# Attention-score phase: one-hot lookahead raised from two groups to three, with row-buffer release and the scalar engine's waits reordered

A Trainium2 kernel in raw Bass, reviewed for correctness before it was run.

## The reference

~~~python
import numpy as np
import jax
import jax.numpy as jnp
def _softmax(x, axis=-1):
    return jax.nn.softmax(x, axis=axis)
def _gelu(x):
    return jax.nn.gelu(x, approximate=True)
def _silu(x):
    return jax.nn.silu(x)
def _sigmoid(x):
    return jax.nn.sigmoid(x)
def _layernorm(x, axis=-1, eps=1e-05):
    m = jnp.mean(x, axis=axis, keepdims=True)
    v = jnp.var(x, axis=axis, keepdims=True)
    return (x - m) / jnp.sqrt(v + eps)
def _scatter_add(tgt, idx, src, axis=0):
    return tgt.at[idx].add(src)
def _segment_sum(src, seg, n):
    return jax.ops.segment_sum(src, seg, n)
kernel_name = 'mk_gnn_resnorm_d4_gnn_r8_589de8'
def setup_inputs(seed: int=0):
    np.random.seed(seed)
    _w = jnp.asarray
    def _rec_inputs():
        import jax
        import jax.numpy as jnp
        _gk = jax.random.key(seed)
        x = -0.000202 + 1 * jax.random.normal(jax.random.fold_in(_gk, 1), (6250, 128), jnp.float32)
        _s = jax.random.randint(jax.random.fold_in(_gk, 2), (100000,), 0, 6250, jnp.int32)
        _d = jax.random.randint(jax.random.fold_in(_gk, 3), (100000,), 0, 6250, jnp.int32)
        _loop = jnp.arange(6250, dtype=jnp.int32)
        src = jnp.concatenate([_s, _d, _loop])
        dst = jnp.concatenate([_d, _s, _loop])
        _o = jnp.argsort(dst, stable=True)
        src = src[_o]
        dst = dst[_o]
        edge_weight = jax.random.uniform(jax.random.fold_in(_gk, 13), (206250,), jnp.float32, 0.0, 0.999998)
        edge_weight1 = jax.random.uniform(jax.random.fold_in(_gk, 14), (206250, 1), jnp.float32, 0.0, 0.999998)
        return (x, src, dst, edge_weight, edge_weight1)
    x, src, dst, edge_weight, edge_weight1 = _rec_inputs()
    def _L0_gnn_setup():
        import jax, jax.numpy as jnp
        import numpy as np
        N = 6250
        E = 100000
        F = 128
        UNITS = 128
        ATT_UNITS = 128
        HEADS = 8
        def segment_softmax(scores, seg, num_segments):
            smax = jax.ops.segment_max(scores, seg, num_segments=num_segments)
            sexp = jnp.exp(scores - smax[seg])
            ssum = jax.ops.segment_sum(sexp, seg, num_segments=num_segments)
            return sexp / ssum[seg]
        key = jax.random.key(seed)
        ks = jax.random.split(key, 6)
        s = 1.0 / np.sqrt(F).astype(np.float32)
        return {'x': jax.random.normal(ks[0], (N, F), dtype=jnp.float32), 'edge_index': jax.random.randint(ks[1], (2, E), 0, N, dtype=jnp.int32), 'query_kernel': jax.random.normal(ks[2], (F, ATT_UNITS), dtype=jnp.float32) * s, 'query_bias': jnp.zeros((ATT_UNITS,), jnp.float32), 'key_kernel': jax.random.normal(ks[3], (F, ATT_UNITS), dtype=jnp.float32) * s, 'key_bias': jnp.zeros((ATT_UNITS,), jnp.float32), 'kernel': jax.random.normal(ks[4], (F, UNITS), dtype=jnp.float32) * s, 'bias': jnp.zeros((UNITS,), jnp.float32)}
    _L0_gnn_all = _L0_gnn_setup()
    _L0_gnn_in = {k: v for k, v in _L0_gnn_all.items() if k in ('query_kernel', 'query_bias', 'key_kernel', 'key_bias', 'kernel', 'bias')}
    del _L0_gnn_all
    def _L1_gnn_setup():
        import jax, jax.numpy as jnp
        import numpy as np
        N, E, C = (12500, 200000, 128)
        EPS = 1e-05
        def _bn(x, g, b):
            mu = jnp.mean(x, axis=0)
            var = jnp.mean((x - mu) ** 2, axis=0)
            return g * (x - mu) * jax.lax.rsqrt(var + EPS) + b
        key = jax.random.key(seed)
        ks = jax.random.split(key, 8)
        s = 1.0 / np.sqrt(C)
        return {'h': jax.random.normal(ks[0], (N, C), jnp.float32), 'src': jax.random.randint(ks[1], (E,), 0, N, jnp.int32), 'dst': jax.random.randint(ks[2], (E,), 0, N, jnp.int32), 'theta_w': jax.random.normal(ks[3], (C, C), jnp.float32) * s, 'phi_w': jax.random.normal(ks[4], (C, C), jnp.float32) * s, 'fc1_w': jax.random.normal(ks[5], (C, C), jnp.float32) * s, 'bn0_g': jnp.ones((C,), jnp.float32), 'bn0_b': jnp.zeros((C,), jnp.float32), 'bn1_g': jnp.ones((C,), jnp.float32), 'bn1_b': jnp.zeros((C,), jnp.float32)}
    _L1_gnn_all = _L1_gnn_setup()
    _L1_gnn_in = {k: v for k, v in _L1_gnn_all.items() if k in ('theta_w', 'phi_w', 'fc1_w', 'bn0_g', 'bn0_b', 'bn1_g', 'bn1_b')}
    del _L1_gnn_all
    def _L2_gnn_setup():
        import jax, jax.numpy as jnp
        import numpy as np
        N_NODES = 6250
        N_EDGES = 100000
        IN_DIM = 128
        HID_DIM = 128
        BN_EPS = 1e-05
        key = jax.random.key(seed)
        ks = jax.random.split(key, 7)
        x = jax.random.normal(ks[0], (N_NODES, IN_DIM), dtype=jnp.float32)
        edge_index = jax.random.randint(ks[1], (2, N_EDGES), 0, N_NODES, dtype=jnp.int32)
        edge_attr = jax.random.uniform(ks[2], (N_EDGES, 1), dtype=jnp.float32)
        W = jax.random.normal(ks[3], (IN_DIM, HID_DIM), dtype=jnp.float32) / np.sqrt(IN_DIM)
        b = jnp.zeros((HID_DIM,), dtype=jnp.float32)
        gamma = jnp.ones((HID_DIM,), dtype=jnp.float32)
        beta = jnp.zeros((HID_DIM,), dtype=jnp.float32)
        return {'x': x, 'edge_index': edge_index, 'edge_attr': edge_attr, 'W': W, 'b': b, 'gamma': gamma, 'beta': beta}
    _L2_gnn_all = _L2_gnn_setup()
    _L2_gnn_in = {k: v for k, v in _L2_gnn_all.items() if k in ('W', 'b', 'gamma', 'beta')}
    del _L2_gnn_all
    def _L3_gnn_setup():
        import jax, jax.numpy as jnp
        import numpy as np
        EPS = 0.0
        key = jax.random.key(seed)
        kx, ke, kw, k1, k2 = jax.random.split(key, 5)
        N, E, D, H = (12500, 75000, 128, 128)
        x = jax.random.normal(kx, (N, D), dtype=jnp.float32)
        edge_index = jax.random.randint(ke, (2, E), 0, N, dtype=jnp.int64)
        edge_weight = jax.random.uniform(kw, (E,), dtype=jnp.float32)
        W1 = jax.random.normal(k1, (D, H), dtype=jnp.float32) * (1.0 / np.sqrt(D))
        b1 = jnp.zeros((H,), dtype=jnp.float32)
        W2 = jax.random.normal(k2, (H, D), dtype=jnp.float32) * (1.0 / np.sqrt(H))
        b2 = jnp.zeros((D,), dtype=jnp.float32)
        return {'x': x, 'edge_index': edge_index, 'edge_weight': edge_weight, 'W1': W1, 'b1': b1, 'W2': W2, 'b2': b2}
    _L3_gnn_all = _L3_gnn_setup()
    _L3_gnn_in = {k: v for k, v in _L3_gnn_all.items() if k in ('W1', 'b1', 'W2', 'b2')}
    del _L3_gnn_all
    return {'x': x, 'src': src, 'dst': dst, 'edge_weight': edge_weight, 'edge_weight1': edge_weight1, 'L0_gnn_query_kernel': _L0_gnn_in['query_kernel'], 'L0_gnn_query_bias': _L0_gnn_in['query_bias'], 'L0_gnn_key_kernel': _L0_gnn_in['key_kernel'], 'L0_gnn_key_bias': _L0_gnn_in['key_bias'], 'L0_gnn_kernel': _L0_gnn_in['kernel'], 'L0_gnn_bias': _L0_gnn_in['bias'], 'L1_gnn_theta_w': _L1_gnn_in['theta_w'], 'L1_gnn_phi_w': _L1_gnn_in['phi_w'], 'L1_gnn_fc1_w': _L1_gnn_in['fc1_w'], 'L1_gnn_bn0_g': _L1_gnn_in['bn0_g'], 'L1_gnn_bn0_b': _L1_gnn_in['bn0_b'], 'L1_gnn_bn1_g': _L1_gnn_in['bn1_g'], 'L1_gnn_bn1_b': _L1_gnn_in['bn1_b'], 'L2_gnn_W': _L2_gnn_in['W'], 'L2_gnn_b': _L2_gnn_in['b'], 'L2_gnn_gamma': _L2_gnn_in['gamma'], 'L2_gnn_beta': _L2_gnn_in['beta'], 'L3_gnn_W1': _L3_gnn_in['W1'], 'L3_gnn_b1': _L3_gnn_in['b1'], 'L3_gnn_W2': _L3_gnn_in['W2'], 'L3_gnn_b2': _L3_gnn_in['b2']}
def reference(x, src, dst, edge_weight, edge_weight1, L0_gnn_query_kernel, L0_gnn_query_bias, L0_gnn_key_kernel, L0_gnn_key_bias, L0_gnn_kernel, L0_gnn_bias, L1_gnn_theta_w, L1_gnn_phi_w, L1_gnn_fc1_w, L1_gnn_bn0_g, L1_gnn_bn0_b, L1_gnn_bn1_g, L1_gnn_bn1_b, L2_gnn_W, L2_gnn_b, L2_gnn_gamma, L2_gnn_beta, L3_gnn_W1, L3_gnn_b1, L3_gnn_W2, L3_gnn_b2):
    import jax
    import jax.numpy as jnp
    def _L0_gnn_ref(x, edge_index, query_kernel, query_bias, key_kernel, key_bias, kernel, bias):
        import jax, jax.numpy as jnp
        import numpy as np
        N = 6250
        E = 100000
        F = 128
        UNITS = 128
        ATT_UNITS = 128
        HEADS = 8
        def segment_softmax(scores, seg, num_segments):
            smax = jax.ops.segment_max(scores, seg, num_segments=num_segments)
            sexp = jnp.exp(scores - smax[seg])
            ssum = jax.ops.segment_sum(sexp, seg, num_segments=num_segments)
            return sexp / ssum[seg]
        num_nodes = x.shape[0]
        loop = jnp.arange(num_nodes, dtype=edge_index.dtype)
        row = jnp.concatenate([edge_index[0], loop])
        col = jnp.concatenate([edge_index[1], loop])
        Q = jax.nn.relu(x @ query_kernel + query_bias)[row]
        K = jax.nn.relu(x @ key_kernel + key_bias)[col]
        V = (x @ kernel)[col]
        Qh = Q.reshape(-1, HEADS, ATT_UNITS // HEADS)
        Kh = K.reshape(-1, HEADS, ATT_UNITS // HEADS)
        att = jnp.sum(Qh * Kh, axis=-1)
        alpha = segment_softmax(att, row, num_nodes)
        Vh = V.reshape(-1, HEADS, UNITS // HEADS)
        msg = Vh * alpha[:, :, None]
        out = jax.ops.segment_sum(msg, row, num_segments=num_nodes)
        out = out.reshape(num_nodes, UNITS)
        out = out + bias
        return out
    def _L1_gnn_ref(h, src, dst, theta_w, phi_w, fc1_w, bn0_g, bn0_b, bn1_g, bn1_b):
        import jax, jax.numpy as jnp
        import numpy as np
        N, E, C = (12500, 200000, 128)
        EPS = 1e-05
        def _bn(x, g, b):
            mu = jnp.mean(x, axis=0)
            var = jnp.mean((x - mu) ** 2, axis=0)
            return g * (x - mu) * jax.lax.rsqrt(var + EPS) + b
        n = h.shape[0]
        x_src = h[src]
        x_dst = h[dst]
        e = (x_dst - x_src) @ theta_w.T + x_src @ phi_w.T
        e = jax.nn.relu(_bn(e, bn0_g, bn0_b))
        e = e @ fc1_w.T
        e = jax.nn.relu(_bn(e, bn1_g, bn1_b))
        agg = jax.ops.segment_sum(e, dst, num_segments=n)
        cnt = jax.ops.segment_sum(jnp.ones((e.shape[0],), e.dtype), dst, num_segments=n)
        x = agg / jnp.maximum(cnt, 1.0)[:, None]
        return jax.nn.relu(x + h)
    def _L2_gnn_ref(x, edge_index, edge_attr, W, b, gamma, beta):
        import jax, jax.numpy as jnp
        import numpy as np
        N_NODES = 6250
        N_EDGES = 100000
        IN_DIM = 128
        HID_DIM = 128
        BN_EPS = 1e-05
        n = x.shape[0]
        loop = jnp.arange(n, dtype=edge_index.dtype)
        src = jnp.concatenate([edge_index[0], loop])
        dst = jnp.concatenate([edge_index[1], loop])
        deg = jax.ops.segment_sum(jnp.ones_like(dst, dtype=x.dtype), dst, num_segments=n)
        dinv = jnp.where(deg > 0, jax.lax.rsqrt(deg), 0.0)
        norm = dinv[src] * dinv[dst]
        h = x @ W
        msg = h[src] * norm[:, None]
        agg = jax.ops.segment_sum(msg, dst, num_segments=n) + b
        y = jax.nn.relu(agg)
        mean = jnp.mean(y, axis=0)
        var = jnp.var(y, axis=0)
        return gamma * (y - mean) * jax.lax.rsqrt(var + BN_EPS) + beta
    def _L3_gnn_ref(x, edge_index, edge_weight, W1, b1, W2, b2):
        import jax, jax.numpy as jnp
        import numpy as np
        EPS = 0.0
        N = x.shape[0]
        src, dst = (edge_index[0], edge_index[1])
        msg = edge_weight[:, None] * x[src]
        agg = jax.ops.segment_sum(msg, dst, num_segments=N)
        out = (1.0 + EPS) * x + agg
        h = jax.nn.relu(out @ W1 + b1)
        return h @ W2 + b2
    edge_index = jnp.stack([src, dst])
    x = _layernorm(x + _L0_gnn_ref(x, edge_index, L0_gnn_query_kernel, L0_gnn_query_bias, L0_gnn_key_kernel, L0_gnn_key_bias, L0_gnn_kernel, L0_gnn_bias), axis=-1)
    x = _layernorm(x + _L1_gnn_ref(x, src, dst, L1_gnn_theta_w, L1_gnn_phi_w, L1_gnn_fc1_w, L1_gnn_bn0_g, L1_gnn_bn0_b, L1_gnn_bn1_g, L1_gnn_bn1_b), axis=-1)
    x = _layernorm(x + _L2_gnn_ref(x, edge_index, edge_weight1, L2_gnn_W, L2_gnn_b, L2_gnn_gamma, L2_gnn_beta), axis=-1)
    x = _layernorm(x + _L3_gnn_ref(x, edge_index, edge_weight, L3_gnn_W1, L3_gnn_b1, L3_gnn_W2, L3_gnn_b2), axis=-1)
    return x
_drawn_inputs = setup_inputs
def setup_inputs(seed=0):
    import zlib
    import numpy as np
    out = dict(_drawn_inputs(seed))
    spreads = {'L0_gnn_query_bias': (0.0, 0.1),
     'L0_gnn_key_bias': (0.0, 0.1),
     'L0_gnn_bias': (0.0, 0.1),
     'L1_gnn_bn0_g': (1.0, 0.577),
     'L1_gnn_bn0_b': (0.0, 0.715),
     'L1_gnn_bn1_g': (1.0, 0.2),
     'L1_gnn_bn1_b': (0.0, 0.1),
     'L2_gnn_b': (0.0, 0.1),
     'L2_gnn_gamma': (1.0, 0.2),
     'L2_gnn_beta': (0.0, 0.1),
     'L3_gnn_b1': (0.0, 0.362),
     'L3_gnn_b2': (0.0, 0.1)}
    factors = {}
    for name, (base, spread) in spreads.items():
        noise = np.random.default_rng([zlib.crc32(name.encode()), seed]).standard_normal(out[name].shape)
        drawn = base * np.exp(spread * noise) if base else spread * noise
        out[name] = jnp.asarray(drawn.astype(out[name].dtype))
    for name, factor in factors.items():
        out[name] = (out[name] * factor).astype(out[name].dtype)
    return out
~~~

## The kernel before

This version passed the check below.

Parts that the change does not touch are left out, as marked.

~~~python
from contextlib import ExitStack
import concourse.bass as bass
from concourse import mybir
F32 = mybir.dt.float32
BF16 = mybir.dt.bfloat16
I32 = mybir.dt.int32
I16 = mybir.dt.int16
U32 = mybir.dt.uint32
U8 = mybir.dt.uint8
ALU = mybir.AluOpType
ACT = mybir.ActivationFunctionType
AX = mybir.AxisListType.X
P = 128
D = 128
H = 8
HD = D // H
G = 4
GE = G * P
U = 4
RUN = 8
EPS = 1e-5
FAR = 1.0e6
# ... lines 23 to 51 left out
class Semaphores:
    def __init__(self, nc, ctx):
        self.nc, self.ctx, self.free = nc, ctx, []
    def take(self, name):
        return self.free.pop() if self.free else self.ctx.enter_context(self.nc.semaphore(name))
# ... lines 57 to 63 left out
def scope(nc, ctx, k):
    taken = []
    def sb(name, cols, dt=F32, parts=P):
        return ctx.enter_context(nc.sbuf_tensor(name, [parts, cols], dt))
    def ps(name, cols, dt=F32):
        return ctx.enter_context(nc.psum_tensor(name, [P, cols], dt))
    def sem(name, own=False):
        if own:
            return k["sems"].ctx.enter_context(nc.semaphore(name))
# ... lines 73 to 123 left out
def phase_sort_input(nc, s, z, k, a, key_in, other_in, weight_in, tag):
    with ExitStack() as ctx:
        sb, ps, sem = scope(nc, ctx, k)
        W = z.C * P
# ... lines 128 to 159 left out
        with nc.Block() as block:
# ... lines 161 to 188 left out
            def _(dve):
# ... lines 190 to 219 left out
                for n, (src, c0, col, _) in enumerate(lots):
# ... lines 221 to 224 left out
                    nc.vector.tensor_copy(dst, tps[n % 2][:, 0:w]).then_inc(evacuated, 1)
                dve.wait_ge(evacuated, len(lots))
                c.go(nc.vector.memset(a["key"][:, W:], 0.0))
                c.go(nc.vector.memset(a["hi"][:, W:], 0.0))
# ... lines 229 to 297 left out
def phase_block_counts(nc, s, z, k, a, tag):
    NB1, W = s.NB1, 16 * s.NB1
    with ExitStack() as ctx:
        sb, ps, sem = scope(nc, ctx, k)
        R = range(2)
# ... lines 303 to 459 left out
def phase_positions(nc, s, z, k, a, tag, counted=None):
    with ExitStack() as ctx:
# ... lines 462 to 479 left out
        S = {n: [sem(f"{n}{h}") for h in lots] for n in ("krow_in", "oh_turned", "oh_copied", "looked", "counted", "summed", "pos_ready", "ranked")}
# ... lines 481 to 694 left out
def sort_state(nc, s, z, ctx, L, tag):
    def sb(name, cols, dt=F32, parts=P):
        return ctx.enter_context(nc.sbuf_tensor(name + tag, [parts, cols], dt))
    W = z.C * P
    return dict(counts=L["counts"], first=sb("first", s.NB1), in_block=sb("in_block", s.NB1), gblock=sb("gblock", z.NGS), block_rows=sb("block_rows", 2 * s.NB1 + 3, I32, 1),
                rows=nc.dram_tensor("rows" + tag, [max(z.NGS * GE, W * P) + 16 * P + GE, 4], F32).ap(),
                disorder=sb("disorder", 1, I32, 1),
                keyrow=nc.dram_tensor("keyrow" + tag, [W * P + 16 * P], F32).ap())
def sort_arrays(nc, z, ctx, a, tag):
    W = z.C * P
    for name, cols, dt in (("key", W + 16, F32), ("hi", W + 16, BF16), ("lo", W + 16, BF16), ("pay", W * 4, F32)):
        a[name] = ctx.enter_context(nc.sbuf_tensor(name + tag, [P, cols], dt))
FIELDS = 5
# ... lines 708 to 713 left out
class Buckets:
    def __init__(self, nc, s, z, ctx):
# ... lines 716 to 723 left out
        def sb(name, cols, dt=F32, parts=P):
            return ctx.enter_context(nc.sbuf_tensor(name, [parts, cols], dt))
# ... lines 726 to 729 left out
        def dram(name, shape, dt):
            return nc.dram_tensor("bucket_" + name, shape, dt).ap()
# ... lines 732 to 752 left out
def phase_bucket_ranks(nc, s, z, k, a, L, B, T):
    C = z.NGS * G
# ... lines 755 to 897 left out
def phase_bucket_tables(nc, s, z, k, a, L, B, T, kept):
    NB1, OV, XC = s.NB1, B.OV, B.XC
    F = 1 + OV
    with ExitStack() as ctx:
# ... lines 902 to 918 left out
        rows = nc.dram_tensor("win_rows", [3, B.XW], F32).ap()
# ... lines 920 to 1039 left out
def phase_bucket_fill(nc, s, z, k, L, B, T):
    NT, OV, FQ = B.AT, B.OV, FIELDS
    with ExitStack() as ctx:
# ... lines 1043 to 1054 left out
        SP_ = FQ * NT * G
# ... lines 1056 to 1143 left out
class Ring:
    def __init__(self, n, size, spare=False):
        spare = spare and n % size == 1
        self.size = size + spare
        self.slots = [size if spare and q == n - 1 else q % size for q in range(n)]
        self.uses = [self.slots.count(r) for r in range(self.size)]
    def slot(self, q):
        return self.slots[q]
    def before(self, w, q):
        return self.done(w, self.slots[q]) + self.slots[:q].count(self.slots[q])
    def done(self, w, r):
        return w * self.uses[r]
    def user_before(self, q):
        same = [p for p, r in enumerate(self.slots) if r == self.slots[q]]
        at = same.index(q)
# ... lines 1159 to 1172 left out
def phase_spmm(nc, s, k, B, table, width, acc, weighted, tag):
    NQ, AT, OV, FG = B.NQ, B.AT, B.OV, FIELDS * G
    R = Ring(NQ, 4)
    with ExitStack() as ctx:
# ... lines 1177 to 1187 left out
        paired, oh_made, adj_made, adj_copied, used = ([sem(f"sp_{x}{r}") for r in range(R.size)]
                                                       for x in ("paired", "oh_made", "adj_made", "adj_copied", "used"))
        last_q = NQ - 1
        with nc.Block() as block:
            @block.sync
# ... lines 1193 to 1195 left out
            def _(dve):
# ... lines 1197 to 1199 left out
                with dve.Fori(0, nw) as w:
# ... lines 1201 to 1216 left out
                    for q in range(NQ):
                        if q + 1 < NQ:
                            pair(q + 1)
                        if weighted:
                            weigh(q)
                    dve.wait_ge(oh_made[R.slot(last_q)], R.before(w, last_q) + 1)
                    dve.sem_inc(lists_free, 1)
            @block.tensor
            def _(pe):
# ... lines 1226 to 1229 left out
                with pe.Fori(0, nw) as w:
                    for q in range(NQ + 1):
# ... lines 1232 to 1245 left out
                        if q >= 1:
# ... lines 1247 to 1249 left out
                            if p == 0:
                                pe.wait_ge(gathered, w + 1)
                            if p == last_q:
                                pe.wait_ge(over_set, w + 1)
                            for t in range(B.held(p)):
# ... lines 1255 to 1260 left out
            def _(act):
# ... lines 1262 to 1264 left out
                with act.Fori(0, nw) as w:
                    for q in range(NQ):
# ... lines 1267 to 1269 left out
                        nc.scalar.copy(adj[r][:, 0:B.held(q) * P], aps[r][:, 0:B.held(q) * P]).then_inc(adj_copied[r], 1)
                    r = R.slot(last_q)
                    act.wait_ge(used[r], R.before(w, last_q) + 2)
                    act.wait_ge(total_free, w + 1)
                    nc.scalar.copy(total[:, :], out[:, :]).then_inc(gathered, 1)
            @block.gpsimd
            def _(pool):
                nw = B.windows(pool, s)
                r = R.slot(last_q)
                pool.wait_ge(cleared, 1)
                pool.sem_inc(gathered, 1)
# ... lines 1281 to 1286 left out
                with pool.Fori(0, nw) as w:
# ... lines 1288 to 1297 left out
                    pool.sem_inc(total_free, 1)
def piece_of(B, q):
    return next(n for n, (a, b) in enumerate(B.pieces) if a <= q < b)
def load_piece(B, eng, w, n, buf, landed, rows=None):
# ... lines 1302 to 1307 left out
def row_hots(nc, k, B, out, buf, q):
    a, b = B.pieces[piece_of(B, q)]
    n = B.held(q) * P
    return nc.vector.tensor_scalar(out[:, :].rearrange("p (f x) -> p f x", f=2)[:, :, 0:n],
                                   buf[:, :].rearrange("p (f x) -> p f x", f=2)[:, :, (q - a) * GE:(q - a) * GE + n],
                                   k["iota1_p"][:, 0:1], None, ALU.is_equal)
def phase_bucket_sort(nc, s, k, B):
    NT, AT, NQ, FQ, RC = B.NT, B.AT, B.NQ, FIELDS, B.raw_cols
    R, LAG = Ring(NQ, 3, True), 2
    with ExitStack() as ctx:
# ... lines 1318 to 1335 left out
        l_made, ranked, rk_set, oh_made, placed = ([sem(f"bs_{x}{r}") for r in range(R.size)] for x in
                                                           ("l_made", "ranked", "rk_set", "oh_made", "placed"))
        last_q = NQ - 1
        fields = sps[:, :].rearrange("p (q j f) -> p f q j", j=G, f=FQ)
        with nc.Block() as block:
# ... lines 1341 to 1407 left out
            def _(act):
# ... lines 1409 to 1411 left out
                with act.Fori(0, nw) as w:
                    for q in range(NQ):
# ... lines 1414 to 1416 left out
                        nc.scalar.copy(rk[r][:, 0:B.held(q)], rps[r][:, 0:B.held(q)]).then_inc(rk_set[r], 1)
                    act.wait_ge(placed[R.slot(last_q)], R.before(w, last_q) + 2)
                    act.wait_ge(kept, w + 1)
                    act.wait_ge(rows_turned, w * 2 + 2)
# ... lines 1421 to 1432 left out
            def _(dve):
# ... lines 1434 to 1447 left out
                with dve.Fori(0, nw) as w:
# ... lines 1449 to 1456 left out
                    for q in range(NQ + LAG):
# ... lines 1458 to 1465 left out
                        if q >= LAG:
# ... lines 1467 to 1470 left out
                            pair_hot(nc, oh[r][:, 0:B.held(p) * P], k["iota_2"], P, rk[r][:, 0:B.held(p)], B.held(p) // 2).then_inc(oh_made[r], 1)
                    dve.wait_ge(l_made[R.slot(last_q)], R.before(w, last_q) + 2)
                    dve.sem_inc(keys_free, 1)
                    r = R.slot(last_q)
                    dve.wait_ge(placed[r], R.before(w, last_q) + 2)
                    dve.sem_inc(raw_free, 1)
                    dve.wait_ge(kept, w + 1)
# ... lines 1478 to 1483 left out
def phase_load(nc, k, loads, name):
    with ExitStack() as ctx:
        sb, ps, sem = scope(nc, ctx, k)
        loaded = sem("small_loaded")
        with nc.Block() as block:
            @block.sync
            def _(sp):
                for dst, src in loads:
                    sp.dma_start(dst, src).then_inc(loaded, 16)
                sp.wait_ge(loaded, 16 * len(loads))
def phase_dense(nc, s, k, src, weights, bias, outs, tag):
    F, R = weights.shape[1], 3
# ... lines 1496 to 1578 left out
def store_tables(sp, pairs, stored):
    for table, tile, F in pairs:
        sp.dma_start(table.rearrange("(b p) f -> p b f", p=P), tile[:, :].rearrange("p (b f) -> p b f", f=F)).then_inc(stored, 16)
    sp.wait_ge(stored, 16 * len(pairs))
def phase_store(nc, k, pairs):
    with ExitStack() as ctx:
# ... lines 1585 to 1618 left out
                act.wait_ge(var_ready, 1)
                nc.scalar.activation(sd[:, :], m[:, :], ACT.Sqrt).then_inc(sd_ready, 1)
def set_index(nc, gather, idx, i, u):
    return nc.vector.tensor_copy(idx[u][:, :], gather[:, bass.ds(((i - 1) * U + u) * G, G)])
def phase_self_scores(nc, s, k, qf, kf, own, most):
    with ExitStack() as ctx:
        sb, ps, sem = scope(nc, ctx, k)
        W = 10
        prod = sb("ss_prod", W * D)
        step = sem("ss_step")
        with nc.Block() as block:
            @block.vector
            def _(dve):
                c = Chain(dve, step)
                for b in range(0, s.NB1, W):
                    n = min(W, s.NB1 - b)
                    c.step(nc.vector.tensor_tensor(prod[:, 0:n * D], qf[:, b * D:(b + n) * D], kf[:, b * D:(b + n) * D], ALU.mult))
                    c.step(nc.vector.tensor_reduce(own[:, b * H:(b + n) * H], prod[:, 0:n * D].rearrange("p (m d) -> p m d", d=HD), AX, ALU.add))
                c.step(nc.vector.tensor_copy(most[:, :], own[:, :]))
def phase_scores(nc, s, k, B, QP, KP):
    NQ, NT, OV, TW = B.NQ, B.NT, B.OV, 3 * D
    X, O = Ring(NQ, 2), Ring(NQ, 3, True)
    k0 = max(X.uses)
    NP = len(B.pieces)
    last_q = NQ - 1
    with ExitStack() as ctx:
        sb, ps, sem = scope(nc, ctx, k)
        buf = [sb(f"s_rows{n}", 2 * GE * (b - a), BF16) for n, (a, b) in enumerate(B.pieces)]
        oht = [sb(f"s_oht{r}", 2 * GE, BF16) for r in range(O.size)]
        far, minus = sb("s_far", GE, BF16), sb("s_minus", 1)
        shared = range(3, NQ - 1, 2)
        qs, prod = ([sb(f"s_{x}{r}", G * D) for r in range(X.size)] for x in ("qs", "prod"))
        kb, over = sb("s_kb", TW, BF16), sb("s_over", OV * TW, BF16)
        att = sb("s_att", 2 * NT * H)
        qps, kps = ([ps(f"s_{x}{r}", G * D) for r in range(X.size)] for x in ("qps", "kps"))
        rows_in = [sem(f"s_rows_in{n}", own=True) for n in range(NP)]
        att_stored = sem("s_att_stored", own=True)
        rows_free = [sem(f"s_rows_free{n}") for n in range(NP)]
        rows_go, kb_set, over_set, cleared = (sem("s_" + x) for x in ("rows_go", "kb_set", "over_set", "cleared"))
        q_made, q_copied, k_made, prod_made, summed = ([sem(f"s_{x}{r}") for r in range(X.size)] for x in
                                                       ("q_made", "q_copied", "k_made", "prod_made", "summed"))
        oht_made = [sem(f"s_oht_made{r}") for r in range(O.size)]
        far_made, act_made = sem("s_far_made"), sem("s_act_made")
        def row_of(f, q):
            a, b = B.pieces[piece_of(B, q)]
            return buf[piece_of(B, q)][:, (f * (b - a) + q - a) * GE:(f * (b - a) + q - a + 1) * GE]
        with nc.Block() as block:
            @block.sync
            def _(sp):
                nw = B.windows(sp, s)
                r = X.slot(last_q)
                sp.sem_inc(att_stored, 32)
                def store(w):
# ... lines 1672 to 1690 left out
            def _(pool):
                r = X.slot(last_q)
                for x in range(X.size):
                    pool.sem_inc(q_copied[x], 1)
                    pool.sem_inc(prod_made[x], 1)
                    pool.sem_inc(k_made[x], k0)
                with pool.Fori(0, B.windows(pool, s)) as w:
                    b = B.block(pool, s, w)
                    vs = [pool.value_load(B.ovsb[0:1, bass.ds(b * OV + j, 1)], min_val=0, max_val=s.NB) for j in range(OV)]
                    pool.wait_ge(k_made[r], X.done(w, r) + k0)
                    pool.sem_inc(rows_go, 1)
                    nc.gpsimd.tensor_copy(kb[:, :], KP[:, bass.ds(b * TW, TW)]).then_inc(kb_set, 1)
                    for j, v in enumerate(vs):
                        last = nc.gpsimd.tensor_copy(over[:, j * TW:(j + 1) * TW], QP[:, bass.ds(v * TW, TW)])
                    last.then_inc(over_set, 1)
            @block.vector
            def _(dve):
                nw = B.windows(dve, s)
                nc.vector.memset(att[:, :], 0.0).then_inc(cleared, 1)
                nc.vector.tensor_scalar(minus[:, :], k["iota1_p"][:, :], -1.0, None, ALU.mult).then_inc(cleared, 1)
                dve.wait_ge(cleared, 2)
                for n in range(NP):
                    dve.sem_inc(rows_free[n], 1)
                for x in range(X.size):
                    dve.sem_inc(summed[x], 1)
                def hots(w, q):
                    n, r = piece_of(B, q), O.slot(q)
                    dve.wait_ge(rows_in[n], w * 16 + 16)
                    back, p = O.user_before(q)
                    dve.wait_ge(k_made[X.slot(p)], X.before(w, p) + (1 + k0 + back * X.uses[X.slot(p)]))
                    if q in shared:
                        nc.vector.tensor_scalar(oht[r][:, 0:GE], row_of(0, q), k["iota1_p"][:, 0:1], None, ALU.is_equal).then_inc(oht_made[r], 1)
                    else:
                        row_hots(nc, k, B, oht[r], buf[n], q).then_inc(oht_made[r], 1)
                    if q + 1 == B.pieces[n][1]:
                        dve.wait_ge(oht_made[r], O.before(w, q) + 1)
                        here = [p for p in shared if p < B.pieces[n][1]]
                        if here:
                            dve.wait_ge(act_made, w * len(shared) + (len(here) + 1))
                        dve.sem_inc(rows_free[n], 1)
                def first_hots(q):
                    dve.wait_ge(rows_in[0], 16)
                    row_hots(nc, k, B, oht[O.slot(q)], buf[0], q).then_inc(oht_made[O.slot(q)], 1)
                first_hots(0)
                first_hots(1)
                with dve.Fori(0, nw) as w:
                    half = (w & 1) * (NT * H)
                    dve.wait_ge(att_stored, w * 32 + 32)
                    for q in range(NQ):
                        x = X.slot(q)
                        dve.wait_ge(q_copied[x], X.before(w, q) + 2)
                        dve.wait_ge(k_made[x], X.before(w, q) + (1 + k0))
                        dve.wait_ge(summed[x], X.before(w, q) + 1)
                        nc.vector.tensor_tensor(prod[x][:, 0:B.held(q) * D], qs[x][:, 0:B.held(q) * D], kps[x][:, 0:B.held(q) * D], ALU.mult).then_inc(prod_made[x], 1)
                        if q + 2 < NQ:
                            hots(w, q + 2)
                        else:
                            hots(w + 1, q + 2 - NQ)
                        dve.wait_ge(prod_made[x], X.before(w, q) + 2)
                        n = B.held(q)
                        nc.vector.tensor_reduce(att[:, bass.ds(half, NT * H)].rearrange("p (j q h) -> p q j h", j=G, h=H)[:, q, 0:n],
                                                prod[x][:, 0:n * D].rearrange("p (j h d) -> p j h d", j=n, d=HD), AX, ALU.add).then_inc(summed[x], 1)
            @block.tensor
            def _(pe):
                with pe.Fori(0, B.windows(pe, s)) as w:
                    for q in range(NQ):
                        x, r = X.slot(q), O.slot(q)
                        pe.wait_ge(oht_made[r], O.before(w, q) + 1)
                        if q in shared:
                            pe.wait_ge(act_made, w * len(shared) + (shared.index(q) + 2))
                        pe.wait_ge(q_copied[x], X.before(w, q) + 1)
                        if q == last_q:
                            pe.wait_ge(over_set, w + 1)
                        for j in range(B.held(q)):
                            t = q * G + j
                            table = QP[:, t * TW:(t + 1) * TW] if t < s.NB else over[:, (t - s.NB) * TW:(t - s.NB + 1) * TW]
                            for c in range(3):
                                last = nc.tensor.matmul(qps[x][:, j * D:(j + 1) * D], oht[r][:, j * P:(j + 1) * P], table[:, c * D:(c + 1) * D],
                                                        start=(c == 0), stop=(c == 2))
                        last.then_inc(q_made[x], 1)
                        pe.wait_ge(prod_made[x], X.before(w, q) + 1)
                        if q == 0:
                            pe.wait_ge(kb_set, w + 1)
                        for j in range(B.held(q)):
                            for c in range(3):
                                last = nc.tensor.matmul(kps[x][:, j * D:(j + 1) * D], oht[r][:, GE + j * P:GE + (j + 1) * P], kb[:, c * D:(c + 1) * D],
                                                        start=(c == 0), stop=(c == 2))
                        last.then_inc(k_made[x], 1)
            @block.scalar
            def _(act):
                act.wait_ge(cleared, 2)
                act.sem_inc(act_made, 1)
                with act.Fori(0, B.windows(act, s)) as w:
                    for q in range(NQ):
                        x = X.slot(q)
                        p, n = q + 2, w * len(shared)
                        if p in shared:
                            back, user = O.user_before(p)
                            act.wait_ge(rows_in[piece_of(B, p)], w * 16 + 16)
                            act.wait_ge(k_made[X.slot(user)], X.before(w, user) + (1 + k0 + back * X.uses[X.slot(user)]))
                            act.wait_ge(act_made, n + (shared.index(p) + 1))
                            nc.scalar.activation(far[:, :], row_of(1, p), ACT.Square, bias=minus[:, 0:1]).then_inc(far_made, 1)
                        act.wait_ge(q_made[x], X.before(w, q) + 1)
                        act.wait_ge(prod_made[x], X.before(w, q) + 1)
                        nc.scalar.copy(qs[x][:, 0:B.held(q) * D], qps[x][:, 0:B.held(q) * D]).then_inc(q_copied[x], 1)
                        if p in shared:
                            act.wait_ge(far_made, n + shared.index(p) + 1)
                            nc.scalar.activation(oht[O.slot(p)][:, GE:], far[:, :], ACT.Relu, bias=1.0, scale=-1.0).then_inc(act_made, 1)
def phase_maxima(nc, s, k, B, most):
    NQ, NT, OV = B.NQ, B.NT, B.OV
    W, HQ = NT * H, NQ * H
    R = Ring(NQ, 4)
    with ExitStack() as ctx:
        sb, ps, sem = scope(nc, ctx, k)
        att, ends, mask = sb("x_att", W), sb("x_ends", 2 * NT, BF16), sb("x_mask", 2 * GE, F32, HQ)
        run = sb("x_run", GE, F32, HQ)
        rest, parts = sb("x_rest", W), [sb(f"x_part{c}", W, BF16) for c in range(3)]
        oh = [sb(f"x_oh{r}", GE, BF16) for r in range(R.size)]
        tps, bps, mps = ps("x_tps", GE), ps("x_bps", W), ps("x_mps", W)
        ins, att_in = sem("x_in", own=True), sem("x_att_in", own=True)
        free, go, turned, scanned, back, split, maxed = (
            sem("x_" + x) for x in ("free", "go", "turned", "scanned", "back", "split", "maxed"))
        oh_made, used = ([sem(f"x_{x}{r}") for r in range(R.size)] for x in ("oh_made", "used"))
        with nc.Block() as block:
            @block.sync
            def _(sp):
                nw = B.windows(sp, s)
                def load(n, w):
                    half = n & 1
                    sp.wait_ge(turned, n + 1)
                    sp.wait_ge(free, n + 1)
                    sp.sem_inc(go, 1)
# ... lines 1823 to 1836 left out
            def _(pe):
# ... lines 1838 to 1847 left out
                with pe.Fori(0, B.windows(pe, s)) as w:
                    pe.wait_ge(scanned, w + 2)
                    pe.wait_ge(split, w * 5 + 1)
                    for j in range(G):
                        last = nc.tensor.transpose(bps[:, j * HQ:(j + 1) * HQ], run[:, j * P:(j + 1) * P], k["ident"][0:HQ, 0:HQ])
                    last.then_inc(back, 1)
                    turn(w + 1)
                    pe.wait_ge(split, w * 5 + 6)
# ... lines 1856 to 1866 left out
            def _(dve):
                dve.sem_inc(free, 2)
                for r in range(R.size):
                    dve.sem_inc(used[r], 1)
                dve.sem_inc(back, 1)
                dve.sem_inc(maxed, 1)
                r_last, S = R.slot(NQ - 1), s.NB * H
                def scan(w):
                    half = w & 1
                    dve.wait_ge(ins, w * 32 + 32)
                    dve.wait_ge(turned, w + 2)
                    dve.wait_ge(back, w + 1)
                    nc.vector.tensor_tensor_scan(run[:, :], mask[:, half * GE:(half + 1) * GE] if isinstance(w, int) else mask[:, bass.ds(half * GE, GE)],
                                                 tps[0:HQ, :], 0.0, ALU.mult, ALU.max).then_inc(scanned, 1)
# ... lines 1881 to 1909 left out
            def _(act):
                r_last = R.slot(NQ - 1)
                with act.Fori(0, B.windows(act, s)) as w:
                    act.wait_ge(back, w + 2)
                    act.wait_ge(used[r_last], R.done(w, r_last) + 1)
                    nc.scalar.copy(parts[0][:, :], bps[:, :]).then_inc(split, 1)
# ... lines 1916 to 1919 left out
def phase_attention_start(nc, s, k, own, most, mparts, vf, acc):
    M = D + H
# ... lines 1922 to 1946 left out
def phase_messages(nc, s, k, B, VP, mparts, acc):
    NQ, NT, OV, TW, M = B.NQ, B.NT, B.OV, 3 * D, D + H
    W, MW = NT * H, 3 * H
    X, O = Ring(NQ, 2), Ring(NQ, 4, True)
    v0 = max(X.uses)
    NP = len(B.pieces)
    last_q = NQ - 1
    with ExitStack() as ctx:
        sb, ps, sem = scope(nc, ctx, k)
# ... lines 1956 to 1972 left out
        with nc.Block() as block:
# ... lines 1974 to 1994 left out
            def _(dve):
# ... lines 1996 to 1998 left out
                for x in range(X.size):
# ... lines 2000 to 2002 left out
                    dve.sem_inc(less[x], 1)
                def hots(w, q):
                    n, r = piece_of(B, q), O.slot(q)
                    dve.wait_ge(rows_in[n], w * 16 + 16)
                    back, p = O.user_before(q)
                    dve.wait_ge(v_made[X.slot(p)], X.before(w, p) + (1 + v0 + back * X.uses[X.slot(p)]))
                    row_hots(nc, k, B, oht[r], buf[n], q).then_inc(oht_made[r], 1)
                    if q + 1 == B.pieces[n][1]:
# ... lines 2011 to 2015 left out
                with dve.Fori(0, B.windows(dve, s)) as w:
# ... lines 2017 to 2027 left out
                    for q in range(NQ):
# ... lines 2029 to 2037 left out
                        if q + 2 < NQ:
                            hots(w, q + 2)
                        else:
                            hots(w + 1, q + 2 - NQ)
                        if q + 1 < NQ:
                            lessen(q + 1)
                    dve.wait_ge(less[X.slot(last_q)], X.before(w, last_q) + 2)
                    dve.sem_inc(lists_free, 1)
            @block.tensor
            def _(pe):
# ... lines 2048 to 2051 left out
                with pe.Fori(0, B.windows(pe, s)) as w:
                    def most(q):
                        x, r = X.slot(q), O.slot(q)
                        pe.wait_ge(oht_made[r], O.before(w, q) + 1)
                        before = X.slot(q - 1 if q else last_q)
                        pe.wait_ge(less[before], X.before(w, q - 1) + 2 if q else X.done(w, before) + 1)
                        if q == last_q:
                            pe.wait_ge(vb_set, w + 1)
                        for j in range(B.held(q)):
# ... lines 2061 to 2076 left out
                    def turn(q):
                        r = O.slot(q)
                        before = X.slot(q - 1 if q else last_q)
                        pe.wait_ge(oh_made[before], X.before(w, q - 1) + 2 if q else X.done(w, before) + 1)
                        for j in range(B.held(q)):
# ... lines 2082 to 2101 left out
            def _(act):
# ... lines 2103 to 2113 left out
                with act.Fori(0, B.windows(act, s)) as w:
# ... lines 2115 to 2135 left out
                    for q in range(NQ):
# ... lines 2137 to 2141 left out
                        elif q in (5, 7, 9)[0:OV]:
                            vs.append(over_of(b, len(vs)))
                        elif q == last_q:
                            act.wait_ge(v_made[X.slot(q)], X.before(w, q) + (1 + v0))
                            act.sem_inc(go, 1)
# ... lines 2147 to 2170 left out
def phase_attention_out(nc, s, k, acc, bias):
    M = D + H
# ... lines 2173 to 2192 left out
def phase_edge_tiles(nc, s, k, B, PP, RP, e_tiles, stats):
    NQ, NT, OV, TW = B.NQ, B.NT, B.OV, 3 * D
    X, O = Ring(NQ, 4, True), Ring(NQ, 3, True)
    e0 = max(X.uses)
    NP = len(B.pieces)
    last_q = NQ - 1
    with ExitStack() as ctx:
        sb, ps, sem = scope(nc, ctx, k)
# ... lines 2201 to 2210 left out
        with nc.Block() as block:
# ... lines 2212 to 2225 left out
            def _(pool):
                r = X.slot(last_q)
                for x in range(X.size):
                    pool.sem_inc(e_made[x], e0)
# ... lines 2230 to 2239 left out
            def _(dve):
                nc.vector.memset(stats[:, :], 0.0).then_inc(cleared, 1)
                dve.wait_ge(cleared, 1)
                for m in range(NP):
                    dve.sem_inc(rows_free[m], 1)
                def hots(w, q):
                    m, r = piece_of(B, q), O.slot(q)
                    dve.wait_ge(rows_in[m], w * 16 + 16)
                    back, p = O.user_before(q)
                    dve.wait_ge(e_made[X.slot(p)], X.before(w, p) + (1 + e0 + back * X.uses[X.slot(p)]))
                    row_hots(nc, k, B, oht[r], buf[m], q).then_inc(oht_made[r], 1)
                    if q + 1 == B.pieces[m][1]:
# ... lines 2252 to 2256 left out
                with dve.Fori(0, fast_windows(dve, s, B)) as w:
                    for q in range(NQ):
                        x = X.slot(q)
                        if q + 2 < NQ:
                            hots(w, q + 2)
                        else:
                            hots(w + 1, q + 2 - NQ)
                        dve.wait_ge(e_copied[x], X.before(w, q) + 2)
                        nc.vector.bn_stats(stats[:, bass.ds(w * (NQ * 6) + q * 6, 6)], es[x][:, 0:B.held(q) * P]).then_inc(stat[x], 1)
            @block.tensor
            def _(pe):
                with pe.Fori(0, fast_windows(pe, s, B)) as w:
                    for q in range(NQ):
                        x, r = X.slot(q), O.slot(q)
                        pe.wait_ge(oht_made[r], O.before(w, q) + 1)
                        pe.wait_ge(e_copied[x], X.before(w, q) + 1)
                        if q == last_q:
                            pe.wait_ge(over_set, w + 1)
                        n = B.held(q)
# ... lines 2276 to 2304 left out
def phase_fc_tiles(nc, s, k, B, fcT, sc, sh, e_tiles, stats, empty):
    NQ = B.NQ
    X, I = Ring(NQ, 4, True), Ring(NQ, 8)
    R = range(X.size)
    a0 = max(X.uses)
    with ExitStack() as ctx:
        sb, ps, sem = scope(nc, ctx, k)
# ... lines 2312 to 2316 left out
        with nc.Block() as block:
            @block.sync
            def _(sp):
                for u in R:
                    sp.sem_inc(a_made[u], a0)
                with sp.Fori(0, fast_windows(sp, s, B)) as w:
                    for q in range(NQ):
                        back, p = I.user_before(q)
                        sp.wait_ge(a_made[X.slot(p)], X.before(w, p) + (1 + a0 + back * X.uses[X.slot(p)]))
                        sp.sem_inc(go, 1)
                        m = B.held(q) * P
# ... lines 2328 to 2366 left out
def phase_out_tiles(nc, s, k, B, fcs, shrow, sc, sh, e_tiles, acc, counts):
    NQ, NT, FG = B.NQ, B.NT, FIELDS * G
    D1 = D + 1
    X = Ring(NQ, 4, True)
    R = range(X.size)
    last_q = NQ - 1
    with ExitStack() as ctx:
        sb, ps, sem = scope(nc, ctx, k)
# ... lines 2375 to 2383 left out
        with nc.Block() as block:
# ... lines 2385 to 2404 left out
            def _(act):
# ... lines 2406 to 2424 left out
                with act.Fori(0, fast_windows(act, s, B)) as w:
                    for q in range(NQ):
# ... lines 2427 to 2429 left out
                        else:
                            normalise(w + 1, q + 3 - NQ)
                    r = X.slot(last_q)
                    act.wait_ge(summed[r], X.before(w, last_q) + 2)
                    nc.scalar.copy(acc[:, bass.ds(w * D, D)], sps[:, 0:D])
                    nc.scalar.copy(counts[:, bass.ds(w, 1)], sps[:, D:]).then_inc(copied, 1)
            @block.tensor
            def _(pe):
# ... lines 2438 to 2449 left out
                with pe.Fori(0, fast_windows(pe, s, B)) as w:
                    for q in range(NQ):
# ... lines 2452 to 2460 left out
                        for j in range(B.held(q)):
                            last = nc.tensor.matmul(sps[:, :], oh[x][:, j * P:(j + 1) * P], zr[x][:, j * D1:(j + 1) * D1],
                                                    start=(q == 0 and j == 0), stop=(q == last_q and j == B.held(q) - 1))
                        last.then_inc(summed[x], 1)
            @block.vector
# ... lines 2466 to 2492 left out
def phase_edge_sums(nc, s, z, k, L, PP, table, e_dram, stats, kept):
    with ExitStack() as ctx:
        sb, ps, sem = scope(nc, ctx, k)
        R = range(U)
# ... lines 2497 to 2504 left out
        S = {n: [sem(f"e_{n}{u}") for u in R] for n in
# ... lines 2506 to 2631 left out
def phase_fc_stats(nc, s, z, k, L, fcT, sc, sh, e_dram, stats):
    with ExitStack() as ctx:
        sb, ps, sem = scope(nc, ctx, k)
        R = range(U)
# ... lines 2636 to 2638 left out
        S = {n: [sem(f"f_{n}{u}") for u in R] for n in ("e_in", "a_made", "z_made", "stat")}
# ... lines 2640 to 2698 left out
def phase_edge_out(nc, s, z, k, L, fcs, shrow, sc, sh, e_dram, acc, counts, kept):
    D1 = D + 1
    with ExitStack() as ctx:
        sb, ps, sem = scope(nc, ctx, k)
        R = range(U)
# ... lines 2704 to 2711 left out
        S = {n: [sem(f"o_{n}{u}") for u in R] for n in ("e_in", "a_made", "z_made", "z_shifted", "z_relu", "oh_made", "summed", "copied")}
# ... lines 2713 to 2906 left out
def phase_turn(nc, k, pairs, tag):
    with ExitStack() as ctx:
# ... lines 2909 to 2912 left out
        with nc.Block() as block:
            @block.vector
            def _(dve):
# ... lines 2916 to 2921 left out
                for n, (dst, src, minus) in enumerate(pairs):
                    nc.vector.tensor_copy(dst, tp[:, n * P:(n + 1) * P]).then_inc(out, 1)
                dve.wait_ge(out, len(pairs))
            @block.tensor
            def _(pe):
                pe.wait_ge(made, len(pairs))
                for n in range(len(pairs)):
                    last = nc.tensor.transpose(tp[:, n * P:(n + 1) * P], diff[n][:, :], k["ident"][:, :])
                last.then_inc(turned, 1)
def gnn_kernel(nc, x, src, dst, edge_weight, q_w, q_b, k_w, k_b, v_w, att_bias, theta, phi, fc1, g0, b0, g1, b1,
# ... lines 2932 to 2934 left out
    NF = s.NB1 * D
    def dram(name, shape):
        return nc.dram_tensor(name, shape, F32).ap()
# ... lines 2938 to 2941 left out
    with ExitStack() as top:
        def tile(ctx, name, cols, dt=F32, parts=P):
            return ctx.enter_context(nc.sbuf_tensor(name, [parts, cols], dt))
# ... lines 2945 to 2949 left out
        L = dict(rounds=tile(top, "rounds_d", 1, I32), block=tile(top, "block_d", zd.NGS, I32, 1), counts=tile(top, "counts_d", s.NB1),
# ... lines 2951 to 2959 left out
        B = Buckets(nc, s, zd, top)
        L.update(slow=tile(top, "slow_rounds", 1, I32, 1), paths=tile(top, "paths", 2))
        kept = (dram("kept_place", [P, zd.NGS * G]), nc.dram_tensor("kept_gather", [P, (zd.NGS + U) * G], U32).ap())
        with ExitStack() as c0:
            C = zd.NGS * G
            L.update(place=tile(c0, "place_d", C), gather=tile(c0, "gather_d", (zd.NGS + U) * G, U32), weight=tile(c0, "weight_d", C))
            phase_lists(nc, s, zd, k, by_dst, L, "_d")
            T = dict(fields=tile(c0, "b_fields", C * FIELDS, BF16), slot=tile(c0, "b_slot", C, BF16), key=tile(c0, "b_key", C),
# ... lines 2968 to 2973 left out
        with ExitStack() as c0:
            abias = tile(c0, "abias", D)
            own, most = tile(c0, "own_score", s.NB1 * H), tile(c0, "most", s.NB1 * H)
            with ExitStack() as c1:
                QP, KP = (tile(c1, name, 3 * NF, BF16) for name in ("q_parts", "k_parts"))
# ... lines 2979 to 3005 left out
        with ExitStack() as c0:
            PP, RP = (tile(c0, name, 3 * NF, BF16) for name in ("p_parts", "r_parts"))
# ... lines 3008 to 3077 left out
_INS = ["x", "src", "dst", "edge_weight", "L0_gnn_query_kernel", "L0_gnn_query_bias", "L0_gnn_key_kernel", "L0_gnn_key_bias",
# ... lines 3079 to 3081 left out
def kernel(**inputs):
# ... lines 3083 to 3087 left out
    for name in _INS:
        a = _np.ascontiguousarray(inputs[name])
        arrays[f"in_{name}_dram"] = a
        args.append(nc.dram_tensor(f"in_{name}_dram", a.shape, mybir.dt.from_np(a.dtype), kind="ExternalInput").ap())
    args.append(nc.dram_tensor("out_dram", inputs["x"].shape, F32, kind="ExternalOutput").ap())
# ... lines 3093 to 3096 left out
~~~

## The change

The score phase builds one-hot matrices from row lists, gathers query and key rows with matmuls and reduces their products to per-head scores. The change prepares one-hots three groups ahead instead of two, so TensorE finds its stationary operands ready sooner. Returning a row buffer to the loader moves behind the reduction, so VectorE no longer stalls on its own one-hot write. ScalarE's `Square` no longer waits for the old one-hot slot; only the `Relu` that overwrites the slot does.

~~~diff
--- before.py
+++ after.py
@@ -1639,9 +1639,9 @@
     NQ, NT, OV, TW = B.NQ, B.NT, B.OV, 3 * D
     X, O = Ring(NQ, 2), Ring(NQ, 3, True)
     k0 = max(X.uses)
     NP = len(B.pieces)
-    last_q = NQ - 1
+    last_q, AHEAD = NQ - 1, 3
     with ExitStack() as ctx:
         sb, ps, sem = scope(nc, ctx, k)
         buf = [sb(f"s_rows{n}", 2 * GE * (b - a), BF16) for n, (a, b) in enumerate(B.pieces)]
         oht = [sb(f"s_oht{r}", 2 * GE, BF16) for r in range(O.size)]
@@ -1721,8 +1721,10 @@
                     if q in shared:
                         nc.vector.tensor_scalar(oht[r][:, 0:GE], row_of(0, q), k["iota1_p"][:, 0:1], None, ALU.is_equal).then_inc(oht_made[r], 1)
                     else:
                         row_hots(nc, k, B, oht[r], buf[n], q).then_inc(oht_made[r], 1)
+                def give_back(w, q):
+                    n, r = piece_of(B, q), O.slot(q)
                     if q + 1 == B.pieces[n][1]:
                         dve.wait_ge(oht_made[r], O.before(w, q) + 1)
                         here = [p for p in shared if p < B.pieces[n][1]]
                         if here:
@@ -1730,10 +1732,10 @@
                         dve.sem_inc(rows_free[n], 1)
                 def first_hots(q):
                     dve.wait_ge(rows_in[0], 16)
                     row_hots(nc, k, B, oht[O.slot(q)], buf[0], q).then_inc(oht_made[O.slot(q)], 1)
-                first_hots(0)
-                first_hots(1)
+                for q in range(AHEAD):
+                    first_hots(q)
                 with dve.Fori(0, nw) as w:
                     half = (w & 1) * (NT * H)
                     dve.wait_ge(att_stored, w * 32 + 32)
                     for q in range(NQ):
@@ -1741,16 +1743,15 @@
                         dve.wait_ge(q_copied[x], X.before(w, q) + 2)
                         dve.wait_ge(k_made[x], X.before(w, q) + (1 + k0))
                         dve.wait_ge(summed[x], X.before(w, q) + 1)
                         nc.vector.tensor_tensor(prod[x][:, 0:B.held(q) * D], qs[x][:, 0:B.held(q) * D], kps[x][:, 0:B.held(q) * D], ALU.mult).then_inc(prod_made[x], 1)
-                        if q + 2 < NQ:
-                            hots(w, q + 2)
-                        else:
-                            hots(w + 1, q + 2 - NQ)
+                        wp, p = (w, q + AHEAD) if q + AHEAD < NQ else (w + 1, q + AHEAD - NQ)
+                        hots(wp, p)
                         dve.wait_ge(prod_made[x], X.before(w, q) + 2)
                         n = B.held(q)
                         nc.vector.tensor_reduce(att[:, bass.ds(half, NT * H)].rearrange("p (j q h) -> p q j h", j=G, h=H)[:, q, 0:n],
                                                 prod[x][:, 0:n * D].rearrange("p (j h d) -> p j h d", j=n, d=HD), AX, ALU.add).then_inc(summed[x], 1)
+                        give_back(wp, p)
             @block.tensor
             def _(pe):
                 with pe.Fori(0, B.windows(pe, s)) as w:
                     for q in range(NQ):
@@ -1782,20 +1783,20 @@
                 act.sem_inc(act_made, 1)
                 with act.Fori(0, B.windows(act, s)) as w:
                     for q in range(NQ):
                         x = X.slot(q)
-                        p, n = q + 2, w * len(shared)
+                        p, n = q + AHEAD, w * len(shared)
                         if p in shared:
-                            back, user = O.user_before(p)
                             act.wait_ge(rows_in[piece_of(B, p)], w * 16 + 16)
-                            act.wait_ge(k_made[X.slot(user)], X.before(w, user) + (1 + k0 + back * X.uses[X.slot(user)]))
                             act.wait_ge(act_made, n + (shared.index(p) + 1))
                             nc.scalar.activation(far[:, :], row_of(1, p), ACT.Square, bias=minus[:, 0:1]).then_inc(far_made, 1)
                         act.wait_ge(q_made[x], X.before(w, q) + 1)
                         act.wait_ge(prod_made[x], X.before(w, q) + 1)
                         nc.scalar.copy(qs[x][:, 0:B.held(q) * D], qps[x][:, 0:B.held(q) * D]).then_inc(q_copied[x], 1)
                         if p in shared:
+                            back, user = O.user_before(p)
                             act.wait_ge(far_made, n + shared.index(p) + 1)
+                            act.wait_ge(k_made[X.slot(user)], X.before(w, user) + (1 + k0 + back * X.uses[X.slot(user)]))
                             nc.scalar.activation(oht[O.slot(p)][:, GE:], far[:, :], ACT.Relu, bias=1.0, scale=-1.0).then_inc(act_made, 1)
 def phase_maxima(nc, s, k, B, most):
     NQ, NT, OV = B.NQ, B.NT, B.OV
     W, HQ = NT * H, NQ * H
~~~

## The check

The check is the build for the chip, then a run in the instruction-level simulator with its race detector on. The run must end, and the outputs must be finite and agree with the reference within bounds. The ways it can end:

A. it passes
B. a data race: two accesses to the same memory (SBUF, PSUM or DRAM) that nothing orders, a PSUM bank conflict among them
C. a semaphore race: a wait that different increments can meet, or an increment or clear that is not ordered with a wait and can change what the wait sees
D. deadlock or hang: instructions wait on each other for ever, whether the build finds the cycle, the simulator stops, or the run times out
E. NaN or inf turns up in an output or on the way
F. wrong values: finite, but they differ from the reference by more than the check allows
G. a read of memory that was never written or still holds another tile's data, or an access out of bounds
H. the build refuses the kernel: no space, an operand or instruction that the hardware rules do not allow, or a check of the builder such as low-precision accumulation
I. the chip stops the program with an error

## The review, before the run

Sizes. 6250 nodes give 49 blocks. With the overflow tiles NQ is taken as 13, which also fits the `n % size == 1` spares. Then X has slots 0,1,0,…,0, uses [7,6] and k0=7. O has slots 0,1,2 repeating, with group 12 alone in slot 3, uses [4,4,4,1]. `shared` is 3,5,7,9,11.

**One-hot slots `oht`.** Lookahead 3 on a ring of 3 means group q+3 overwrites the slot of group q.
- `hots` waits `k_made` for `O.user_before`. For p=3..11 that user is q itself, and VectorE has already waited for the same count before its multiply.
- Group 12's previous user is 12 of the last window: 7w+6+1+7-7 = 7w+7, exactly the total then.
- `hots(w+1, 0)`: previous user 9, 6(w+1)+4+1+7-6 = 6w+12. PE has made 7+6w+5 by then. Equal.
- `first_hots(2)` writes unused slot 2 and gives `oht_made[2]` its count 1, which PE expects as `O.before(0, 2) + 1`.

**ScalarE half.** The `k_made` wait now stands directly before the `Relu` that writes `oht[O.slot(p)][:, GE:]`, the only access it must protect. `Square` touches only `far`, `minus` and `buf`. `far` is protected by `act_made >= n + index + 1`, `minus` by `cleared` and `buf` by `rows_in`. All shared p lie in window w, with users 0,2,4,6,8, so `back` is 0.

**Cycles between engines.** ScalarE at q now waits for `k_made(q)`, after publishing `q_copied(q)`.
- PE's second product for q needs `oht(q)`, `act_made(q)` (ScalarE iteration q-3), `prod_made` of q-2 and `q_copied` of q-2. All are earlier, so there is no cycle.
- If VectorE stands in `hots(w+1, 0)` at q=10, PE can still finish 11 and 12. They need multiplies 9 and 10 and one-hots made at q=8 and q=9.

**Row buffers.** `give_back` waits for its own `oht_made` count and for `act_made >= w*5 + len(here) + 1`, the last shared `Relu` of that piece. Both readers have therefore finished before `rows_free` rises. p=3..12 are visited within window w and p=0..2 of w+1 at q=10..12, so each piece is returned once per window.

**Least trusted place:** `first_hots` has no `give_back`, and `B.pieces` is not shown.
- If piece 0 were (0,3), `first_hots(2)` would consume its last group without raising `rows_free[0]`. The load for window 1 would wait for a return that comes only at q=12, while `hots(1, 0)` at q=10 waits for that load. That is a deadlock.
- If piece 0 ended at 2, the old `first_hots(1)` would already have hung, so it ends at 3 or later.
- Halves (6 or 7) or thirds (4 or 5) are safe; floor quarters (3) are not. The guard `if here:` is needed only for an end of 3, but may be mere caution.
- Extending the loop over hard-coded `buf[0]` suggests that the author knew piece 0 is long enough.

**Loader.** The hidden loader already supplies piece 0 of window nw for groups 0 and 1. Group 2 is in the same piece. The DMA page of the Trainium skill says only the full increment of 16 means landed data; both readers wait `w * 16 + 16`. The next load cannot be issued until both are done.

**PSUM.** `qps` and `kps` have one bank per slot. Their `q_copied`, `prod_made` and `k_made` guards are unchanged, as are the `start`/`stop` groups.

**VectorE read after write.** The Trainium skill's VectorE page warns that the engine does not make its own read-after-write safe. The `prod_made` wait before the reduction is kept.

**Tail.** The extra `hots(nw, 2)` has the same position as the old `hots(nw, 1)`, followed by the last reduction.

**Numerics and space.** Arithmetic, dtypes and allocations are unchanged.

Chances: A 0.72, B 0.04, C 0.03, D 0.16, E 0.01, F 0.02, G 0.01, H 0.01, I 0.00.

Forecast: A.

## The result

The version deadlocked.

~~~text
DeadlockException: Deadlock detected!
simulate(): machine quiescent with 5 timeline(s) still parked — deadlock:
  core 0 I-18506: parked on SemWait { wait: SyncWait { sync_type: semaphore, id: 147, ant_name: Some("s_rows_in0"), wait_mode: sem_ge_reg, wait_value: None, wait_reg: Some("DVE_tmp_5545") }, receive_overhead_ns: 11 }
  core 0 I-18514: parked on SemWait { wait: SyncWait { sync_type: semaphore, id: 130, ant_name: Some("ranked2"), wait_mode: sem_ge_reg, wait_value: None, wait_reg: Some("PE_tmp_5630") }, receive_overhead_ns: 12 }
  core 0 I-18519: parked on SemWait { wait: SyncWait { sync_type: semaphore, id: 148, ant_name: Some("s_rows_in1"), wait_mode: sem_ge_reg, wait_value: None, wait_reg: Some("Activation_tmp_6050") }, receive_overhead_ns: 4 }
  core 0 I-5091: parked on SemWait { wait: SyncWait { sync_type: semaphore, id: 104, ant_name: Some("cleared"), wait_mode: sem_ge_reg, wait_value: None, wait_reg: Some("SP_tmp_5088") }, receive_overhead_ns: 0 }
  core 0 I-5253: parked on SemWait { wait: SyncWait { sync_type: semaphore, id: 139, ant_name: Some("tail_set"), wait_mode: sem_ge_reg, wait_value: None, wait_reg: Some("Pool_tmp_5250") }, receive_overhead_ns: 8 }
  The program has branches, so an instruction said to be still to come may never run.
  Core 0: DVE is stuck at I-18506 (FusedRegOps, just before kernel.py:1311): s_rows_in0 (Sem147) is 16 and must be >= 32. SP I-5096 (DMACopy, kernel.py:1306) adds 16 on each pass of its loop, and SP is stuck in that loop at I-5091; 1 more instruction would add to it.
  Core 0: PL is stuck at I-5253 (EventSemaphore, just before kernel.py:1702): tail_set (Sem139) is 14 and must be >= 21. ACT I-10636 (EventSemaphore, just after kernel.py:2193) would add 16, but comes 458 instructions after I-18519, where ACT is stuck; 32 more instructions would add to it.
  Core 0: PE is stuck at I-18514 (FusedRegOps, just before kernel.py:1769): ranked2 (Sem130) is 4 and must be >= 5. PL I-8895 (EventSemaphore, just before kernel.py:2164) would add 1, but comes 126 instructions after I-5253, where PL is stuck; 48 more instructions would add to it.
  Core 0: SP is stuck at I-5091 (EventSemaphore, just before kernel.py:1306): cleared (Sem104) is 1 and must be >= 2. PE I-8002 (EventSemaphore) would add 1, but comes 688 instructions after I-18514, where PE is stuck; 21 more instructions would add to it.
  Core 0: ACT is stuck at I-18519 (FusedRegOps, just before kernel.py:1791): s_rows_in1 (Sem148) is 16 and must be >= 32. SP I-5103 (DMACopy, kernel.py:1306) adds 16 on each pass of its loop, and SP is stuck in that loop at I-5091.
~~~

## The repair

A later version passed the same check. Against the failing version:

~~~diff
--- before.py
+++ after.py
@@ -1729,18 +1729,20 @@
                         here = [p for p in shared if p < B.pieces[n][1]]
                         if here:
                             dve.wait_ge(act_made, w * len(shared) + (len(here) + 1))
                         dve.sem_inc(rows_free[n], 1)
                 def first_hots(q):
                     dve.wait_ge(rows_in[0], 16)
                     row_hots(nc, k, B, oht[O.slot(q)], buf[0], q).then_inc(oht_made[O.slot(q)], 1)
                 for q in range(AHEAD):
                     first_hots(q)
+                for q in range(AHEAD):
+                    give_back(0, q)
                 with dve.Fori(0, nw) as w:
                     half = (w & 1) * (NT * H)
                     dve.wait_ge(att_stored, w * 32 + 32)
                     for q in range(NQ):
                         x = X.slot(q)
                         dve.wait_ge(q_copied[x], X.before(w, q) + 2)
                         dve.wait_ge(k_made[x], X.before(w, q) + (1 + k0))
                         dve.wait_ge(summed[x], X.before(w, q) + 1)
                         nc.vector.tensor_tensor(prod[x][:, 0:B.held(q) * D], qs[x][:, 0:B.held(q) * D], kps[x][:, 0:B.held(q) * D], ALU.mult).then_inc(prod_made[x], 1)
~~~

## Why

The fault is a row buffer that is used in the prologue and never returned. The change took the release out of `hots` and put it into `give_back`. It also lengthened the prologue to three groups with `for q in range(AHEAD): first_hots(q)`. Nothing in the prologue calls `give_back`. In the earlier version, group 2 of window 0 went through `hots(w, q + 2)` at q=0, and that call raised `rows_free[0]` when group 2 closed its piece. Now group 2 of window 0 is made by `first_hots(2)`, which has no release.

**Sizes.** The tool's numbers give NQ = 13.
- The Pool engine waits for 21 against 14. These are `X.done(w, r) + k0` with steps of 7, so k0 is 7 and NQ is 13 or 14.
- TensorE waits for 5 on a count of 4, just before its query matmul. That equals `O.before(1, 0) + 1` with four uses of slot 0, which fits 13 and not 14.

**Piece 0 ends at 3.** ScalarE stands before the `Square`, waiting for `s_rows_in1` to reach 32, so it is in window 1. It cannot be past q=0 there, because TensorE has not issued the first query matmul of window 1. At q=0 the group is p = 3, so `piece_of(B, 3)` is 1 and piece 0 ends at 3 or sooner. An end of 1 or 2 would have stopped the earlier version in the same way, and that version passed.

**Order of events.** In the code shown, VectorE is the only engine that raises `rows_free[0]`.
1. It adds 1 at the start, and the loader fills piece 0 for window 0.
2. The prologue makes groups 0, 1 and 2. Group 2 is the last of piece 0, but no release follows.
3. In window 0, q=0 to 9 make groups 3 to 12, all from later pieces. At q=10 VectorE reaches `hots(1, 0)` and waits for `s_rows_in0` to reach 32. It holds 16.
4. The sync engine is stuck before its load at 1. It needs 2.
5. The next release of piece 0 in the code is `give_back(1, 2)` at q=12 of window 0, after the place where VectorE stands.

So VectorE waits for the load, and the load waits for VectorE. The other three engines are consequences. TensorE finished window 0, which left `k_made` at 7 + 7 = 14, and then waits for the one-hot of group 0 of window 1. `oht_made[0]` is 4, from groups 0, 3, 6 and 9. Pool waits for window 1's products. ScalarE waits for a later load that the stuck loader has not reached.

Most of the labels ("cleared", "ranked2", "tail_set") are names from earlier phases, because `Semaphores.take` hands out used semaphores. The tool's hints about phases far ahead follow from that reuse.

**The repair.** `for q in range(AHEAD): give_back(0, q)` follows the prologue. For q = 0 and 1 the test `q + 1 == B.pieces[n][1]` is false. For q = 2 it waits for `oht_made[2]` to reach 1, skips the `act_made` wait because `here` is empty, and raises `rows_free[0]` to 2. Only the first return was missing: each window already issues the return for the next window at q=12. The repair is therefore a cure.

It leaves the late `give_back(wp, p)` and ScalarE's reordered `k_made` wait as they were. Since the repaired version passes, neither caused the hang.

**Not settled.** The loader's wait and the list of pieces are left out of the listing. That semaphore 104 is `rows_free[0]` is inferred from its place before the load and from its values 1 and 2.

## On a chip

It would hang on a chip too: the code never raises `rows_free[0]` a second time before VectorE blocks, whatever the timing. The Trainium skill's page on debugging hangs lists unsatisfiable semaphore waits among the causes of a hang. A chip run is not shown.

## The review in hindsight

The review found the mechanism. It wrote that with piece 0 as (0,3) "`first_hots(2)` would consume its last group without raising `rows_free[0]`", and it named the q=10 and q=12 places correctly. It then forecast A and gave D 0.16.

The step that went wrong is "The guard `if here:` is needed only for an end of 3, but may be mere caution." The list of pieces is left out, but this guard was the best visible evidence of where piece 0 ends. `shared` starts at 3, so `here` is empty only for a piece ending at 3 or sooner. The review had already ruled out 2 or less. For any other end, the guard has no case to handle.

The second weak step is "Extending the loop over hard-coded `buf[0]` suggests that the author knew piece 0 is long enough". `buf[0]` only requires that group 2 lies in piece 0, and an end of 3 satisfies that. It says nothing about the release.

The diff also showed an asymmetry that needs no piece list, and the review noted its prologue half ("`first_hots` has no `give_back`"): every `hots(wp, p)` in the loop has a `give_back(wp, p)`, and the prologue's calls have none.

The review's NQ, k0 and uses of slot 0 in both rings agree with the tool's values; its counts of `act_made` are not printed there.

## What to carry to other kernels

When a lookahead grows, work moves from the loop into the prologue. List every semaphore increment that the moved trip used to make, and check that the prologue makes each one, behind the waits that guarded it. When a release is split out of a helper, look for a matching release at every consumer, prologue included. If safety depends on a size that cannot be seen, read the guards around it for the case they were written for, and do not dismiss them as caution.
